# A change to a kernel

A Trainium2 kernel in Tile for eight cores. Each change is traced through the code before it is run; then its result is given, and at the end why.

## The inputs

From the reference program:

~~~python
kernel_name = 'mk_recurrent_d1_jaxref_r8_3e0b0f'
~~~

The reference program's inputs, by name, type and shape, before any split over the cores:

~~~text
L0_attn_x: bfloat16 [8, 512, 128]
L0_attn_Wq: bfloat16 [128, 128]
L0_attn_Wk: bfloat16 [128, 128]
L0_attn_Wv: bfloat16 [128, 128]
L0_attn_Wo: bfloat16 [128, 128]
L0_attn_compressibility: bfloat16 [16, 1, 1]
L0_attn_phase_threshold: bfloat16 [16, 1, 1]
L0_ffn_norm1_w: bfloat16 [128]
L0_ffn_norm2_w: bfloat16 [128]
L0_ffn_wq: bfloat16 [128, 128]
L0_ffn_wk: bfloat16 [128, 128]
L0_ffn_wv: bfloat16 [128, 128]
L0_ffn_wo: bfloat16 [128, 128]
L0_ffn_router_w: bfloat16 [128, 8]
L0_ffn_sh_gate: bfloat16 [128, 256]
L0_ffn_sh_up: bfloat16 [128, 256]
L0_ffn_sh_down: bfloat16 [256, 128]
L0_ffn_e_gate: bfloat16 [8, 128, 256]
L0_ffn_e_up: bfloat16 [8, 128, 256]
L0_ffn_e_down: bfloat16 [8, 256, 128]
~~~

## The kernel

This version passes the check below.

~~~python
import numpy as np
import ml_dtypes
import concourse.bass as bass
import concourse.tile as tile
from concourse import mybir
F32 = mybir.dt.float32
BF = mybir.dt.bfloat16
F16 = mybir.dt.float16
AF = mybir.ActivationFunctionType
OP = mybir.AluOpType
AX = mybir.AxisListType
RSQ8 = 8.0**-0.5
def input_shard_spec():
    return {"L0_attn_x": (("core_a", "core_b", "hbm"), None, None)}
def _consts():
    p = np.arange(128)
    ident = np.eye(128, dtype=np.float32)
    causal = (p[:, None] <= p[None, :]).astype(np.float32)
    rep = (p % 32) // 8
    maskB = np.stack([rep == 2, rep == 1, np.where(p % 32 // 2 == 12, -1.0, 0.0)], axis=1).astype(np.float32)
    maskA = (((p[:, None] % 32) // 16 == np.arange(2)[None, :]) & (p[:, None] % 16 < 8)).astype(np.float32)
    oneA = (((p[:, None] % 32) // 16 == np.arange(2)[None, :]) & (p[:, None] % 16 == 8)).astype(np.float32)
    iota = np.tile(np.arange(8, dtype=np.float32)[None, :], (128, 1))
    selA = np.zeros((16, 4, 128), np.float32)
    for g in range(2):
        for pp in range(128):
            i, b, r = pp // 32, (pp % 32) // 16, pp % 16
            h = 4 * i + 2 * g + b
            if r < 8:
                selA[h, 2 * g, pp] = 1.0
            elif r == 8:
                selA[h, 2 * g + 1, pp] = 1.0
    f32 = np.concatenate([maskB, maskA, oneA, iota, ident], axis=1).astype(np.float32)
    selE = np.zeros((8, 8, 128), np.float32)
    for e in range(8):
        selE[e, e, :] = 1.0
    bf = np.concatenate([ident, causal, causal], axis=1)
    b16 = ml_dtypes.bfloat16
    return f32, selA.reshape(16, 512), bf.astype(b16), selE.reshape(8, 1024).astype(b16)
def kernel(tc, ins, outs):
    nc = tc.nc
    out = outs[0]
    cf_np, sA_np, cb_np, sE_np = _consts()
    cf_d = nc.inline_tensor(cf_np, name="consts_f")
    sA_d = nc.inline_tensor(sA_np, name="consts_sa")
    cb_d = nc.inline_tensor(cb_np, name="consts_b")
    sE_d = nc.inline_tensor(sE_np, name="consts_se")
    I = {k[3:]: v[tuple(slice(None) for _ in v.shape)] for k, v in ins.items()}
    with (
        tc.sbuf_pool(name="cst", bufs=1) as cst,
        tc.sbuf_pool(name="wrk", bufs=2) as wrk,
        tc.psum_pool(name="pss", bufs=3) as pss,
        tc.psum_pool(name="psa", bufs=1) as psa,
    ):
        def sb(name, shape, dt=F32):
            return cst.tile(list(shape), dt, name=name)
        def ps2(dt=F32):
            return pss.tile([128, 2, 512 if dt == F32 else 1024], dt, tag="s", name="s")
        def bankof(tag, shape=(128, 512), dt=F32):
            return psa.tile(list(shape), dt, tag=tag, name=tag)
        x = sb("x", [128, 4, 128], BF)
        nc.sync.dma_start(out=x[:], in_=I["attn_x"][0].rearrange("(p t) d -> p t d", t=4))
        cb = sb("cb", cb_np.shape, BF)
        nc.scalar.dma_start(out=cb[:], in_=cb_d[:, :])
        wA = sb("wA", [128, 4, 128], BF)
        small = sb("small", [128, 4], BF)
        nc.scalar.dma_start(out=small[0:16, 2:3], in_=I["attn_compressibility"].rearrange("h a b -> h (a b)"))
        nc.sync.dma_start(out=wA[:, 0, :], in_=I["attn_Wq"][:, :])
        nc.scalar.dma_start(out=small[0:16, 3:4], in_=I["attn_phase_threshold"].rearrange("h a b -> h (a b)"))
        nc.sync.dma_start(out=wA[:, 1, :], in_=I["attn_Wk"][:, :])
        nc.scalar.preload_act_table_set("natural_log_exp_and_others")
        selA = sb("selA", [16, 512])
        nc.sync.dma_start(out=selA[:], in_=sA_d[:, :])
        cf = sb("cf", cf_np.shape)
        nc.sync.dma_start(out=cf[:], in_=cf_d[:, :])
        wB = sb("wB", [128, 4, 128], BF)
        nc.gpsimd.dma_start(out=wA[:, 2, :], in_=I["attn_Wv"][:, :])
        nc.gpsimd.dma_start(out=wB[:, 0, :], in_=I["ffn_wq"][:, :])
        nc.sync.dma_start(out=wB[:, 1, :], in_=I["ffn_wk"][:, :])
        nc.sync.dma_start(out=small[:, 0:1], in_=I["ffn_norm1_w"].unsqueeze(1))
        nc.sync.dma_start(out=wB[:, 2, :], in_=I["ffn_wv"][:, :])
        nc.sync.dma_start(out=wA[:, 3, :], in_=I["attn_Wo"][:, :])
        nc.sync.dma_start(out=wB[:, 3, :], in_=I["ffn_wo"][:, :])
        nc.sync.dma_start(out=small[:, 1:2], in_=I["ffn_norm2_w"].unsqueeze(1))
        rw = sb("rw", [128, 8], BF)
        nc.sync.dma_start(out=rw[:], in_=I["ffn_router_w"][:, :])
        selE = sb("selE", [8, 1024], BF)
        nc.sync.dma_start(out=selE[:], in_=sE_d[:, :])
        gw = sb("gw", [128, 9, 256], BF)
        uw = sb("uw", [128, 9, 256], BF)
        dw = sb("dw", [128, 9, 2, 128], BF)
        nc.sync.dma_start(out=gw[:, 8, :], in_=I["ffn_sh_gate"][:, :])
        nc.sync.dma_start(out=uw[:, 8, :], in_=I["ffn_sh_up"][:, :])
        nc.sync.dma_start(out=dw[:, 8], in_=I["ffn_sh_down"].rearrange("(f p) d -> p f d", p=128))
        for h in range(2):
            es = slice(4 * h, 4 * h + 4)
            nc.sync.dma_start(out=gw[:, es, :], in_=I["ffn_e_gate"][es].rearrange("e d f -> d e f"))
            nc.sync.dma_start(out=uw[:, es, :], in_=I["ffn_e_up"][es].rearrange("e d f -> d e f"))
            nc.sync.dma_start(
                out=dw[:, es].rearrange("p e f d -> p (e f) d"),
                in_=I["ffn_e_down"][es].rearrange("e (f p) d -> p (e f) d", p=128),
            )
        maskB, oneB, maskA, oneA, iota = cf[:, 0:2], cf[:, 2:3], cf[:, 3:5], cf[:, 5:7], cf[:, 7:15]
        identf = cf[:, 15:143]
        identb, causal = cb[:, 0:128], cb[:, 128:384]
        mhalf = sb("mhalf", [128, 2])
        nc.gpsimd.memset(mhalf[:], -0.5)
        wqA = sb("wqA", [128, 2, 128], BF)
        wkA = sb("wkA", [128, 2, 128], BF)
        nc.gpsimd.memset(wqA[:].bitcast(F32), 0.0)
        nc.gpsimd.memset(wkA[:].bitcast(F32), 0.0)
        vA = sb("vA", [128, 16, 2, 96], BF)
        vB = sb("vB", [128, 16, 2, 96], F16)
        for v in (vA, vB):
            nc.gpsimd.memset(v[:, :, :, 16:48].bitcast(F32), 0.0)
            for mh in range(2):
                nc.gpsimd.memset(v[:, :, mh, :].rearrange("p a (m c) -> p a m c", c=48)[:, :, :, 8:16], 1.0)
        st = sb("st", [128, 4, 6])
        mv = sb("mv", [128, 4, 2])
        for t in range(4):
            nc.vector.bn_stats(st[:, t, :], x[:, t, :])
        for t in range(4):
            nc.vector.bn_aggr(mv[:, t, :], st[:, t, :])
        vv = sb("vv", [128, 2, 4])
        nc.vector.tensor_scalar(vv[:, 0, :], mv[:, :, 1], 1e-5, None, op0=OP.add)
        nc.vector.tensor_scalar(vv[:, 1, :], mv[:, :, 1], 1.0 + 1e-6, 1e-11, op0=OP.mult, op1=OP.add)
        lv = sb("lv", [128, 2, 4])
        nc.scalar.activation(lv[:], vv[:], AF.Ln)
        rr = sb("rr", [128, 2, 4])
        nc.scalar.activation(rr[:], lv[:], AF.Exp, scale=-0.5)
        rA, rB = rr[:, 0, :], rr[:, 1, :]
        xn = sb("xn", [128, 4, 128], BF)
        hn = sb("hn", [128, 4, 128])
        xn32 = sb("xn32", [128, 4, 128])
        for t in range(4):
            nc.vector.tensor_scalar(xn[:, t, :], x[:, t, :], mv[:, t, 0:1], rA[:, t : t + 1], op0=OP.subtract, op1=OP.mult)
        sv = sb("sv", [16, 8])
        nc.scalar.activation(sv[:, 0:1], small[0:16, 2:3], AF.Abs)
        nc.scalar.activation(sv[:, 1:2], sv[:, 0:1], AF.Exp, scale=-1.0)
        nc.scalar.activation(sv[:, 2:3], sv[:, 1:2], AF.Ln, bias=1.0)
        nc.vector.tensor_scalar(sv[:, 3:4], small[0:16, 2:3], 0.0, 1e-6, op0=OP.max, op1=OP.add)
        nc.vector.tensor_tensor(sv[:, 4:5], sv[:, 2:3], sv[:, 3:4], op=OP.add)
        nc.vector.reciprocal(sv[:, 5:6], sv[:, 4:5])
        nc.vector.tensor_scalar(sv[:, 6:7], sv[:, 5:6], RSQ8, None, op0=OP.mult)
        nc.vector.scalar_tensor_tensor(sv[:, 7:8], small[0:16, 3:4], -1.0, sv[:, 5:6], op0=OP.mult, op1=OP.mult)
        ptw = ps2(BF)
        for n in range(2):
            nc.tensor.transpose(ptw[:, 0, 128 * n : 128 * n + 128], wA[:, n, :], identb)
        for n, dst in enumerate((wqA, wkA)):
            src = ptw[:, 0, 128 * n : 128 * n + 128].rearrange("p (i g c) -> p g i c", i=4, g=2)
            for g in range(2):
                d = dst[:, g, :].rearrange("p (c s) -> p c s", s=16)[:, :, 0:8]
                nc.scalar.activation(d, src[:, g].rearrange("p i (b d) -> p i b d", b=2), AF.Copy)
        pxt = ps2(BF)
        for t in range(4):
            nc.tensor.transpose(pxt[:, 0, 128 * t : 128 * t + 128], xn[:, t, :], identb)
        xT = sb("xT", [128, 512], BF)
        nc.scalar.activation(xT[:].rearrange("c (p t) -> c t p", t=4), pxt[:, 0, 0:512].rearrange("c (t p) -> c t p", t=4), AF.Copy)
        psc = ps2()
        for g in range(2):
            nc.tensor.matmul(psc[:, 0, 2 * g : 2 * g + 1], lhsT=selA[:, 256 * g : 256 * g + 128], rhs=sv[:, 6:7], start=True, stop=True)
            nc.tensor.matmul(psc[:, 0, 2 * g + 1 : 2 * g + 2], lhsT=selA[:, 256 * g + 128 : 256 * g + 256], rhs=sv[:, 7:8], start=True, stop=True)
        sbA = sb("sbA", [128, 4])
        nc.vector.tensor_copy(sbA[:], psc[:, 0, 0:4])
        nrm = sb("nrm", [128, 2])
        nc.gpsimd.tensor_copy(nrm[:, 0:1], small[:, 0:1])
        for t in range(4):
            nc.gpsimd.tensor_scalar(hn[:, t, :], x[:, t, :], mv[:, t, 0:1], rB[:, t : t + 1], op0=OP.subtract, op1=OP.mult)
        qA = sb("qA", [128, 2, 512], BF)
        kA = sb("kA", [128, 4, 512], BF)
        def projA(g):
            pq = ps2()
            nc.tensor.matmul(pq[:, 0, :], lhsT=wqA[:, g, :], rhs=xT[:], start=True, stop=True)
            nc.tensor.matmul(pq[:, 1, :], lhsT=wkA[:, g, :], rhs=xT[:], start=True, stop=True)
            nc.vector.tensor_scalar(qA[:, g, :], pq[:, 0, :], sbA[:, 2 * g : 2 * g + 1], sbA[:, 2 * g + 1 : 2 * g + 2], op0=OP.mult, op1=OP.add)
            for b in range(2):
                if b == 0 and g == 0:
                    nc.scalar.activation(kA[:, 2 * g + b, :], pq[:, 1, :], AF.Identity, bias=oneA[:, b : b + 1], scale=maskA[:, b : b + 1])
                else:
                    nc.vector.tensor_scalar(kA[:, 2 * g + b, :], pq[:, 1, :], maskA[:, b : b + 1], oneA[:, b : b + 1], op0=OP.mult, op1=OP.add)
        wvo = sb("wvo", [128, 2, 128], BF)
        hT = sb("hT", [128, 512], BF)
        hL = sb("hL", [128, 512], BF)
        wrep = sb("wrep", [128, 2, 4, 4, 4, 8], BF)
        nc.gpsimd.memset(wrep[:].rearrange("p n m i r d -> p (n m i) r d")[:, :, 3, :], 0.0)
        qkB = sb("qkB", [128, 2, 4, 512], BF)
        def wv_prep():
            ptv = ps2(BF)
            for n in range(2):
                nc.tensor.transpose(ptv[:, 0, 128 * n : 128 * n + 128], wA[:, 2 + n, :], identb)
            nc.vector.tensor_copy(wvo[:].rearrange("p n c -> p (n c)"), ptv[:, 0, 0:256])
        def h_prep():
            pht = ps2()
            for t in range(4):
                nc.tensor.transpose(pht[:, 0, 128 * t : 128 * t + 128], hn[:, t, :], identf)
            nc.vector.tensor_scalar(hT[:], pht[:, 0, :], nrm[:, 0:1], None, op0=OP.mult)
            nc.vector.scalar_tensor_tensor(hL[:], pht[:, 0, :], nrm[:, 0:1], hT[:], op0=OP.mult, op1=OP.subtract)
        def wrep_prep(n):
            for m in range(4):
                src = wB[:, n, :].rearrange("p (i m d) -> p m i d", i=4, m=4)[:, m]
                nc.gpsimd.tensor_copy(wrep[:, n, m, :, 0:3, :], src.unsqueeze(2).broadcast_to([128, 4, 3, 8]))
        def vproj(dst, parts, w):
            pv = ps2()
            for t in range(4):
                for n, lhs in enumerate(parts):
                    nc.tensor.matmul(pv[:, 0, 128 * t : 128 * t + 128], lhsT=lhs[:, 128 * t : 128 * t + 128], rhs=w, start=n == 0, stop=n == len(parts) - 1)
            src = pv[:, 0, :].rearrange("p (a h m c) -> p a h m c", a=16, h=2, m=2)
            for mh in range(2):
                d = dst[:, :, mh, :].rearrange("p a (m c) -> p a m c", c=48)[:, :, :, 0:8]
                nc.vector.tensor_copy(d, src[:, :, mh])
        def projB(m):
            pq = ps2()
            for n in range(2):
                w = wrep[:, n, m].rearrange("p i r d -> p (i r d)")
                nc.tensor.matmul(pq[:, n, :], lhsT=w, rhs=hT[:], start=True, stop=False)
                nc.tensor.matmul(pq[:, n, :], lhsT=w, rhs=hL[:], start=False, stop=True)
            hm = wrk.tile([128, 2, 512], BF, tag="hm", name="hm", bufs=2)
            nc.vector.tensor_scalar(hm[:, 0, :], pq[:, 0, :], maskB[:, 0:1], None, op0=OP.mult)
            nc.vector.tensor_scalar(hm[:, 1, :], pq[:, 1, :], maskB[:, 1:2], oneB, op0=OP.mult, op1=OP.add)
            nc.vector.tensor_tensor(qkB[:, :, m, :], pq[:], hm[:], op=OP.subtract)
        acc = {}
        def bank(key, tag):
            if key not in acc:
                acc[key] = bankof(tag)
            return acc[key]
        def vsl(v, kt, i, m):
            return v[:, kt * 4 + i, m // 2, 32 * (m % 2) : 32 * (m % 2) + 32]
        def s_B(hf, m, kp, p):
            ps = ps2()
            for k in range(2):
                kt = 2 * kp + k
                for j in range(2):
                    i = 2 * p + j
                    r = slice(32 * i, 32 * i + 32)
                    nc.tensor.matmul(ps[:, j, 256 * k : 256 * k + 256], lhsT=qkB[r, 1, m, 128 * kt : 128 * kt + 128], rhs=qkB[r, 0, m, 256 * hf : 256 * hf + 256], start=True, stop=True)
            return ps
        def act_B(hf, m, kp, p, ps):
            P = wrk.tile([128, 2, 2, 256], BF, tag="PB", name="PB", bufs=6)
            nc.scalar.activation(P[:].rearrange("p a b c -> p (a b c)"), ps[:].rearrange("p a b -> p (a b)"), AF.Exp, scale=RSQ8)
            return P
        def av_B(hf, m, kp, Ps):
            X = bank(("B", hf), "accB")
            for k in range(2):
                kt = 2 * kp + k
                first, last = (m % 2 == 0 and kt == 0), (m % 2 == 1 and kt == 3)
                for i in range(4):
                    nc.tensor.matmul(X[32 * i : 32 * i + 32, 256 * (m // 2) : 256 * (m // 2) + 256], lhsT=vsl(vB, kt, i, m), rhs=Ps[i // 2][:, i % 2, k, :], start=first, stop=last, skip_group_check=True)
        A_N = (512, 512, 256)
        A_D = (128, 256, 128)
        A_P = (((0, 0, 0, 512),), ((3, 0, 384, 128), (1, 128, 128, 384)), ((2, 0, 256, 256),))
        def s_A(m, p, kind):
            ps = ps2()
            for kt, c, q0, nq in A_P[kind]:
                for j in range(2):
                    i = 2 * p + j
                    r = slice(32 * i, 32 * i + 32)
                    nc.tensor.matmul(ps[:, j, c : c + nq], lhsT=kA[r, m, 128 * kt : 128 * kt + 128], rhs=qA[r, m // 2, q0 : q0 + nq], start=True, stop=True)
            return ps
        def act_A(m, p, kind, ps):
            n = A_N[kind]
            T = wrk.tile([128, 2, 512], F32, tag="T", name="T", bufs=12)
            nc.scalar.activation(T[:, :, 0:n], ps[:, :, 0:n], AF.Sigmoid, scale=2.0)
            return T
        def dve_A(m, p, kind, T):
            n, nd = A_N[kind], A_D[kind]
            P = wrk.tile([128, 2, 512], BF, tag="PA", name="PA", bufs=12)
            nc.vector.scalar_tensor_tensor(P[:, :, 0:n], T[:, :, 0:n], -1.0, T[:, :, 0:n], op0=OP.add, op1=OP.mult)
            mk = causal[:, 0:nd].unsqueeze(1).broadcast_to([128, 2, nd])
            nc.gpsimd.tensor_tensor(P[:, :, 0:nd], P[:, :, 0:nd], mk, op=OP.mult)
            return P
        def av_A(m, p, kind, P):
            X = bank(("A", m // 2), "accA")
            for kt, c, q0, nq in A_P[kind]:
                first = m % 2 == 0 and kt == 0
                last = m % 2 == 1 and kt == 2
                for j in range(2):
                    i = 2 * p + j
                    nc.tensor.matmul(X[32 * i : 32 * i + 32, q0 : q0 + nq], lhsT=vsl(vA, kt, i, m), rhs=P[:, j, c : c + nq], start=first, stop=last, skip_group_check=True)
        ZA = sb("ZA", [128, 16, 32], F16)
        sA = sb("sA", [128, 512])
        def finish_A(mh):
            X = bank(("A", mh), "accA")
            TX = wrk.tile([128, 16, 2, 16], F32, tag="TX", name="TX", bufs=2)
            nc.vector.transpose(TX[:].rearrange("p a b c -> p (a b c)"), X[:])
            rd = wrk.tile([128, 16, 2], F32, tag="rd", name="rd", bufs=2)
            nc.vector.tensor_scalar(rd[:], TX[:, :, :, 8], -2.5e-7, None, op0=OP.add)
            nc.vector.reciprocal(rd[:], rd[:])
            zz = ZA[:].rearrange("p a (h m d) -> p a h m d", h=2, m=2)[:, :, mh]
            nc.vector.tensor_tensor(zz, TX[:, :, :, 0:8], rd[:].unsqueeze(3).broadcast_to([128, 16, 2, 8]), op=OP.mult)
        def post_A():
            ctxA = sb("ctxA", [128, 512], F16)
            nc.vector.transpose(ctxA[:], ZA[:].rearrange("p a b -> p (a b)"))
            cv = ctxA[:].rearrange("c (p t) -> c t p", t=4)
            pa = bankof("accA")
            for t in range(4):
                nc.tensor.matmul(pa[:, 128 * t : 128 * t + 128], lhsT=cv[:, t, :], rhs=wvo[:, 1, :], start=True, stop=True)
            nc.vector.tensor_copy(sA[:], pa[:])
        X2 = sb("X2", [128, 512])
        h2b = sb("h2b", [128, 512], BF)
        xe = sb("xe", [128, 8, 512], BF)
        def chain(hf):
            def w(name, shape, dt=F32):
                return wrk.tile(list(shape), dt, tag=name, name=name, bufs=2)
            hs = slice(256 * hf, 256 * hf + 256)
            cs = [slice(256 * hf + 128 * t, 256 * hf + 128 * t + 128) for t in range(2)]
            ctx, X = w("ctxB", [128, 256], F16), bank(("B", hf), "accB")
            TX = w("TXB", [128, 2, 8, 2, 16])
            nc.vector.transpose(TX[:].rearrange("p h a b c -> p (h a b c)"), X[:])
            rd = w("rdB", [128, 2, 8, 2])
            nc.vector.reciprocal(rd[:], TX[:, :, :, :, 8])
            Z = w("ZB", [128, 8, 32], F16)
            for mh in range(2):
                zz = Z[:].rearrange("p a (h m d) -> p a h m d", h=2, m=2)[:, :, mh]
                nc.vector.tensor_tensor(zz, TX[:, mh, :, :, 0:8], rd[:, mh].unsqueeze(3).broadcast_to([128, 8, 2, 8]), op=OP.mult)
            nc.vector.transpose(ctx[:], Z[:].rearrange("p a b -> p (a b)"))
            yield
            px = bankof("accA")
            for t in range(2):
                nc.tensor.matmul(px[:, 128 * t : 128 * t + 128], lhsT=ctx[:, 128 * t : 128 * t + 128], rhs=wB[:, 3, :], start=True, stop=True)
            nc.vector.tensor_tensor(X2[:, hs], px[:, 0:256], xn32[:].rearrange("p t d -> p (t d)")[:, hs], op=OP.add)
            ms, junk, r2 = w("ms", [128, 2]), w("junk", [128, 256]), w("r2", [128, 2])
            for t in range(2):
                nc.vector.scalar_tensor_tensor(junk[:, 128 * t : 128 * t + 128], X2[:, cs[t]], 1.0 / 128, X2[:, cs[t]], op0=OP.mult, op1=OP.mult, accum_out=ms[:, t : t + 1])
            nc.vector.tensor_scalar(ms[:], ms[:], 1e-6, None, op0=OP.add)
            nc.gpsimd.tensor_tensor(r2[:], ms[:], mhalf[:], op=OP.pow)
            yield
            h2, ph2 = w("h2", [128, 256]), bankof("accA")
            for t in range(2):
                c = slice(128 * t, 128 * t + 128)
                nc.vector.tensor_scalar(h2[:, c], X2[:, cs[t]], r2[:, t : t + 1], None, op0=OP.mult)
                nc.tensor.transpose(ph2[:, c], h2[:, c], identf)
            h2l = w("h2l", [128, 256], BF)
            nc.vector.tensor_scalar(h2b[:, hs], ph2[:, 0:256], nrm[:, 1:2], None, op0=OP.mult)
            nc.vector.scalar_tensor_tensor(h2l[:], ph2[:, 0:256], nrm[:, 1:2], h2b[:, hs], op0=OP.mult, op1=OP.subtract)
            yield
            pl = bankof("accA", (128, 2, 8))
            for t in range(2):
                nc.tensor.matmul(pl[:, t, :], lhsT=h2b[:, cs[t]], rhs=rw[:], start=True, stop=False)
                nc.tensor.matmul(pl[:, t, :], lhsT=h2l[:, 128 * t : 128 * t + 128], rhs=rw[:], start=False, stop=True)
            lg, mx, ix = w("lg", [128, 2, 8]), w("mx", [128, 2, 8]), w("ix", [128, 2, 8], mybir.dt.uint32)
            nc.vector.tensor_copy(lg[:], pl[:])
            for t in range(2):
                nc.vector.max(mx[:, t, :], lg[:, t, :])
            ee, th = w("ee", [128, 2, 8]), w("th", [128, 2, 8])
            nc.vector.tensor_tensor(ee[:], mx[:], mx[:, :, 0:1].broadcast_to([128, 2, 8]), op=OP.subtract)
            nc.scalar.activation(th[:], ee[:], AF.Tanh, scale=0.5)
            for t in range(2):
                nc.vector.max_index(ix[:, t, :], mx[:, t, :], lg[:, t, :])
            ixf = w("ixf", [128, 2, 2])
            nc.vector.tensor_copy(ixf[:], ix[:, :, 0:2])
            oh = w("oh", [128, 2, 2, 8])
            io = iota.unsqueeze(1).broadcast_to([128, 2, 8])
            for k in range(2):
                nc.vector.tensor_tensor(oh[:, k], io, ixf[:, :, k : k + 1].broadcast_to([128, 2, 8]), op=OP.is_equal)
            yield
            om, sm, dd, u = w("om", [128, 2, 8]), w("sm", [128, 2]), w("dd", [128, 2]), w("u", [128, 2])
            nc.vector.tensor_scalar(om[:], th[:], -1.0, 1.0, op0=OP.mult, op1=OP.add)
            nc.vector.reciprocal(om[:], om[:])
            nc.vector.scalar_tensor_tensor(om[:], th[:], 1.0, om[:], op0=OP.add, op1=OP.mult)
            nc.vector.reduce_sum(sm[:], om[:], axis=AX.X)
            nc.vector.reciprocal(sm[:], sm[:])
            nc.vector.scalar_tensor_tensor(dd[:], om[:, :, 1], -1.0, sm[:], op0=OP.add, op1=OP.mult)
            nc.scalar.activation(u[:], dd[:], AF.Tanh, scale=-0.5)
            w12 = w("w12", [128, 2, 2])
            nc.vector.tensor_scalar(w12[:, :, 0], u[:], 0.5, 0.5, op0=OP.mult, op1=OP.add)
            nc.vector.tensor_scalar(w12[:, :, 1], u[:], -0.5, 0.5, op0=OP.mult, op1=OP.add)
            for k in range(2):
                nc.vector.tensor_tensor(oh[:, k], oh[:, k], w12[:, :, k : k + 1].broadcast_to([128, 2, 8]), op=OP.mult)
            cmb = w("cmb", [128, 2, 8], BF)
            nc.vector.tensor_tensor(cmb[:], oh[:, 0], oh[:, 1], op=OP.add)
            yield
            pct, cT = bankof("accA", (128, 1024), BF), w("cT", [8, 256], BF)
            for t in range(2):
                nc.tensor.transpose(pct[0:8, 128 * t : 128 * t + 128], cmb[:, t, :], identb)
            nc.vector.tensor_copy(cT[:], pct[0:8, 0:256])
            for g in range(2):
                yield
                pc = ps2()
                for k in range(4):
                    e = 4 * g + k
                    nc.tensor.matmul(pc[:, k // 2, 256 * (k % 2) : 256 * (k % 2) + 256], lhsT=selE[:, 128 * e : 128 * e + 128], rhs=cT[:], start=True, stop=True)
                pcv = pc[:].rearrange("p a (b n) -> p (a b) n", b=2)
                nc.vector.tensor_tensor(xe[:, 4 * g : 4 * g + 4, hs], pcv, h2b[:, hs].unsqueeze(1).broadcast_to([128, 4, 256]), op=OP.mult)
        units = [("A", m, p, kind) for m in range(4) for kind in range(3) for p in range(2)]
        units += [("B", hf, m, kp, p) for hf in range(2) for m in range(4) for kp in range(2) for p in range(2)]
        n_A = 24
        def a_due(n):
            ready = 12.0 + 0.96 * n + 2.5 * (n > 8) + 2.5 * (n > 14)
            return int(1 + ((ready - 9.5) / 0.76 if ready < 29 else n_A + (ready - 29) / 0.9))
        every = [sb(f"every{h}", [128, 8, 256], BF) for h in range(2)]
        mine = [sb(f"mine{h}", [128, 256], BF) for h in range(2)]
        eorder = [8] + list(range(8))
        xf = x[:].rearrange("p t d -> p (t d)")
        ov = out.rearrange("r (p t) d -> p r t d", t=4)
        with tc.manual_schedule():
            projA(0)
            todo = {}
            def at(step, f, *a):
                todo.setdefault(step, []).append((f, a))
            at(0, wrep_prep, 0)
            at(1, wrep_prep, 1)
            at(1, wv_prep)
            at(3, vproj, vA, (xT,), wvo[:, 0, :])
            at(5, h_prep)
            at(7, projA, 1)
            at(9, projB, 0)
            at(11, vproj, vB, (hT, hL), wB[:, 2, :])
            at(15, projB, 1)
            at(27, projB, 2)
            at(31, projB, 3)
            def pool_misc():
                nc.gpsimd.tensor_copy(nrm[:, 1:2], small[:, 1:2])
                for t in range(4):
                    nc.gpsimd.tensor_scalar(xn32[:, t, :], x[:, t, :], mv[:, t, 0:1], rA[:, t : t + 1], op0=OP.subtract, op1=OP.mult)
            at(26, pool_misc)
            ch = [chain(0), chain(1)]
            def step_chain(hf):
                next(ch[hf], None)
            b1 = n_A + 16
            for k, s in enumerate((0, 3, 6, 8, 10, 12, 13, 14)):
                at(b1 + s + 1, step_chain, 0)
            state = {}
            dq = []
            def s_of(n):
                if n < len(units):
                    u = units[n]
                    state[n] = (s_A if u[0] == "A" else s_B)(*u[1:])
            last_a = max(a_due(n | 1) for n in range(n_A))
            for n in range(n_A):
                due = a_due(n | 1)
                def go(n=n):
                    av_A(*units[n][1:], state.pop(("P", n)))
                    if n == 11:
                        finish_A(0)
                    if n == 23:
                        finish_A(1)
                        post_A()
                at(due, go)
            s_of(0)
            s_of(1)
            for n in range(len(units)):
                s_of(n + 2)
                u = units[n]
                if u[0] == "A":
                    T = act_A(*u[1:], state.pop(n))
                    state["P", n] = dve_A(*u[1:], T)
                else:
                    state["P", n] = act_B(*u[1:], state.pop(n))
                    if u[4]:
                        at(n + 1, av_B, *u[1:4], (state.pop(("P", n - 1)), state.pop(("P", n))))
                for f, a in todo.pop(n, []):
                    f(*a)
            for k in sorted(todo):
                for f, a in todo[k]:
                    f(*a)
            with tc.collective(replica_groups=[list(range(8))], shared_outs=[every[0][:], every[1][:]], sems=2) as cc:
                def down(hf, py, hh, e, first, last):
                    for f in range(2):
                        for tt in range(2):
                            nc.tensor.matmul(py[:, 128 * tt : 128 * tt + 128], lhsT=hh[:, 256 * f + 128 * tt : 256 * f + 128 * tt + 128], rhs=dw[:, e, f, :], start=first and f == 0 and tt == 0, stop=last and f == 1, skip_group_check=True)
                def final(hf, py):
                    hs = slice(256 * hf, 256 * hf + 256)
                    fin = wrk.tile([128, 256], F32, tag="fin", name="fin")
                    nc.vector.tensor_tensor(fin[:], py[:, 0:256], X2[:, hs], op=OP.add)
                    gg = wrk.tile([128, 256], F32, tag="gg", name="gg")
                    nc.scalar.activation(gg[:], fin[:], AF.Silu)
                    nc.vector.tensor_tensor(gg[:], gg[:], sA[:, hs], op=OP.mult)
                    nc.vector.tensor_tensor(mine[hf][:], gg[:], xf[:, hs], op=OP.add)
                    cc.remote_dma_broadcast_einops(every[hf][:], mine[hf][:], remote_sem=cc.sems[hf], repeat="R p f -> S p R f")
                pend = []
                step_chain(1)
                chain_at = {0: 1, 1: 1, 3: 1, 4: 1, 6: 1, 7: 2, 8: 1}
                for k in range(18):
                    hf, n = divmod(k, 9)
                    e = eorder[n]
                    hs = slice(256 * hf, 256 * hf + 256)
                    if n == 0:
                        py = bankof("accB" if hf == 0 else "accA")
                    pr = ps2()
                    pg, pu = pr[:, 0, :], pr[:, 1, :]
                    src = h2b[:, hs] if e == 8 else xe[:, e, hs]
                    for f in range(2):
                        nc.tensor.matmul(pg[:, 256 * f : 256 * f + 256], lhsT=gw[:, e, 128 * f : 128 * f + 128], rhs=h2b[:, hs], start=True, stop=True)
                    for f in range(2):
                        nc.tensor.matmul(pu[:, 256 * f : 256 * f + 256], lhsT=uw[:, e, 128 * f : 128 * f + 128], rhs=src, start=True, stop=True)
                    sg = wrk.tile([128, 512], BF, tag="sg", name="sg", bufs=4)
                    nc.scalar.activation(sg[:], pg, AF.Silu)
                    hh = wrk.tile([128, 512], BF, tag="hh", name="hh", bufs=4)
                    nc.vector.tensor_tensor(hh[:], pu, sg[:], op=OP.mult)
                    pend.append((down, (hf, py, hh, e, n == 0, n == 8)))
                    if n == 8:
                        pend.append((final, (hf, py)))
                    while len(pend) > 2:
                        f_, a_ = pend.pop(0)
                        f_(*a_)
                    for _ in range(chain_at.get(k, 0)):
                        step_chain(1)
                for f_, a_ in pend:
                    f_(*a_)
                for hf in range(2):
                    cc.wait_inc(cc.sems[hf], 16, acquire=[every[hf][:]])
                    for q in range(2):
                        (nc.sync, nc.scalar)[q].dma_start(out=ov[:, 4 * q : 4 * q + 4, 2 * hf : 2 * hf + 2, :], in_=every[hf][:, 4 * q : 4 * q + 4, :].rearrange("p r (t d) -> p r t d", t=2))
~~~

## The check

Each version is built for the chip and then run in the instruction-level simulator with its race detector on. The run must end, and the outputs must be finite and agree with the reference within bounds. A version can fail by a data race, a semaphore race, a deadlock, NaN or inf, wrong values, a read of memory that it has not written, or a refusal by the build. The simulator fills memory that was never written with NaN and refuses most reads of bytes that still belong to an earlier tile. Tile gives a tile its slot at its first write; tiles of one tag take their slots in the order in which the code first writes them, while other ready work may be reordered; a deadlock over slots is found when the kernel is built.

## Change 1, to the kernel above

~~~diff
--- before.py
+++ after.py
@@ -21,22 +21,18 @@
     maskA = (((p[:, None] % 32) // 16 == np.arange(2)[None, :]) & (p[:, None] % 16 < 8)).astype(np.float32)
     oneA = (((p[:, None] % 32) // 16 == np.arange(2)[None, :]) & (p[:, None] % 16 == 8)).astype(np.float32)
     iota = np.tile(np.arange(8, dtype=np.float32)[None, :], (128, 1))
-    selA = np.zeros((16, 4, 128), np.float32)
+    selA = np.zeros((16, 2, 128), np.float32)
     for g in range(2):
         for pp in range(128):
-            i, b, r = pp // 32, (pp % 32) // 16, pp % 16
-            h = 4 * i + 2 * g + b
-            if r < 8:
-                selA[h, 2 * g, pp] = 1.0
-            elif r == 8:
-                selA[h, 2 * g + 1, pp] = 1.0
-    f32 = np.concatenate([maskB, maskA, oneA, iota, ident], axis=1).astype(np.float32)
+            selA[4 * (pp // 32) + 2 * g + (pp % 32) // 16, g, pp] = 1.0
+    rowA = np.stack([p % 16 < 8, p % 16 == 8] * 2, axis=1)
+    f32 = np.concatenate([maskB, maskA, oneA, iota, rowA, ident], axis=1).astype(np.float32)
     selE = np.zeros((8, 8, 128), np.float32)
     for e in range(8):
         selE[e, e, :] = 1.0
     bf = np.concatenate([ident, causal, causal], axis=1)
     b16 = ml_dtypes.bfloat16
-    return f32, selA.reshape(16, 512), bf.astype(b16), selE.reshape(8, 1024).astype(b16)
+    return f32, selA.reshape(16, 256), bf.astype(b16), selE.reshape(8, 1024).astype(b16)
 def kernel(tc, ins, outs):
     nc = tc.nc
     out = outs[0]
@@ -69,7 +65,7 @@
         nc.scalar.dma_start(out=small[0:16, 3:4], in_=I["attn_phase_threshold"].rearrange("h a b -> h (a b)"))
         nc.sync.dma_start(out=wA[:, 1, :], in_=I["attn_Wk"][:, :])
         nc.scalar.preload_act_table_set("natural_log_exp_and_others")
-        selA = sb("selA", [16, 512])
+        selA = sb("selA", [16, 256])
         nc.sync.dma_start(out=selA[:], in_=sA_d[:, :])
         cf = sb("cf", cf_np.shape)
         nc.sync.dma_start(out=cf[:], in_=cf_d[:, :])
@@ -101,7 +97,7 @@
                 in_=I["ffn_e_down"][es].rearrange("e (f p) d -> p (e f) d", p=128),
             )
         maskB, oneB, maskA, oneA, iota = cf[:, 0:2], cf[:, 2:3], cf[:, 3:5], cf[:, 5:7], cf[:, 7:15]
-        identf = cf[:, 15:143]
+        rowA, identf = cf[:, 15:19], cf[:, 19:147]
         identb, causal = cb[:, 0:128], cb[:, 128:384]
         mhalf = sb("mhalf", [128, 2])
         nc.gpsimd.memset(mhalf[:], -0.5)
@@ -151,33 +147,34 @@
             for g in range(2):
                 d = dst[:, g, :].rearrange("p (c s) -> p c s", s=16)[:, :, 0:8]
                 nc.scalar.activation(d, src[:, g].rearrange("p i (b d) -> p i b d", b=2), AF.Copy)
+        psc = bankof("accB")
+        for g in range(2):
+            nc.tensor.matmul(psc[:, 2 * g : 2 * g + 2], lhsT=selA[:, 128 * g : 128 * g + 128], rhs=sv[:, 6:8], start=True, stop=True)
+        sbA = sb("sbA", [128, 4])
+        nc.vector.tensor_tensor(sbA[:], psc[:, 0:4], rowA, op=OP.mult)
         pxt = ps2(BF)
         for t in range(4):
             nc.tensor.transpose(pxt[:, 0, 128 * t : 128 * t + 128], xn[:, t, :], identb)
         xT = sb("xT", [128, 512], BF)
+        nc.scalar.preload_act_table_set("sigmoid_and_others")
         nc.scalar.activation(xT[:].rearrange("c (p t) -> c t p", t=4), pxt[:, 0, 0:512].rearrange("c (t p) -> c t p", t=4), AF.Copy)
-        psc = ps2()
-        for g in range(2):
-            nc.tensor.matmul(psc[:, 0, 2 * g : 2 * g + 1], lhsT=selA[:, 256 * g : 256 * g + 128], rhs=sv[:, 6:7], start=True, stop=True)
-            nc.tensor.matmul(psc[:, 0, 2 * g + 1 : 2 * g + 2], lhsT=selA[:, 256 * g + 128 : 256 * g + 256], rhs=sv[:, 7:8], start=True, stop=True)
-        sbA = sb("sbA", [128, 4])
-        nc.vector.tensor_copy(sbA[:], psc[:, 0, 0:4])
         nrm = sb("nrm", [128, 2])
         nc.gpsimd.tensor_copy(nrm[:, 0:1], small[:, 0:1])
         for t in range(4):
             nc.gpsimd.tensor_scalar(hn[:, t, :], x[:, t, :], mv[:, t, 0:1], rB[:, t : t + 1], op0=OP.subtract, op1=OP.mult)
         qA = sb("qA", [128, 2, 512], BF)
         kA = sb("kA", [128, 4, 512], BF)
-        def projA(g):
-            pq = ps2()
-            nc.tensor.matmul(pq[:, 0, :], lhsT=wqA[:, g, :], rhs=xT[:], start=True, stop=True)
-            nc.tensor.matmul(pq[:, 1, :], lhsT=wkA[:, g, :], rhs=xT[:], start=True, stop=True)
-            nc.vector.tensor_scalar(qA[:, g, :], pq[:, 0, :], sbA[:, 2 * g : 2 * g + 1], sbA[:, 2 * g + 1 : 2 * g + 2], op0=OP.mult, op1=OP.add)
+        def projA(g, tq, tk):
+            pq = bankof(tq)
+            nc.tensor.matmul(pq[:], lhsT=wqA[:, g, :], rhs=xT[:], start=True, stop=True)
+            pk = bankof(tk)
+            nc.tensor.matmul(pk[:], lhsT=wkA[:, g, :], rhs=xT[:], start=True, stop=True)
+            nc.vector.tensor_scalar(qA[:, g, :], pq[:], sbA[:, 2 * g : 2 * g + 1], sbA[:, 2 * g + 1 : 2 * g + 2], op0=OP.mult, op1=OP.add)
             for b in range(2):
                 if b == 0 and g == 0:
-                    nc.scalar.activation(kA[:, 2 * g + b, :], pq[:, 1, :], AF.Identity, bias=oneA[:, b : b + 1], scale=maskA[:, b : b + 1])
+                    nc.scalar.activation(kA[:, 2 * g + b, :], pk[:], AF.Identity, bias=oneA[:, b : b + 1], scale=maskA[:, b : b + 1])
                 else:
-                    nc.vector.tensor_scalar(kA[:, 2 * g + b, :], pq[:, 1, :], maskA[:, b : b + 1], oneA[:, b : b + 1], op0=OP.mult, op1=OP.add)
+                    nc.vector.tensor_scalar(kA[:, 2 * g + b, :], pk[:], maskA[:, b : b + 1], oneA[:, b : b + 1], op0=OP.mult, op1=OP.add)
         wvo = sb("wvo", [128, 2, 128], BF)
         hT = sb("hT", [128, 512], BF)
         hL = sb("hL", [128, 512], BF)
@@ -185,39 +182,40 @@
         nc.gpsimd.memset(wrep[:].rearrange("p n m i r d -> p (n m i) r d")[:, :, 3, :], 0.0)
         qkB = sb("qkB", [128, 2, 4, 512], BF)
         def wv_prep():
-            ptv = ps2(BF)
+            ptv = bankof("accA", (128, 1024), BF)
             for n in range(2):
-                nc.tensor.transpose(ptv[:, 0, 128 * n : 128 * n + 128], wA[:, 2 + n, :], identb)
-            nc.vector.tensor_copy(wvo[:].rearrange("p n c -> p (n c)"), ptv[:, 0, 0:256])
+                nc.tensor.transpose(ptv[:, 128 * n : 128 * n + 128], wA[:, 2 + n, :], identb)
+            nc.vector.tensor_copy(wvo[:].rearrange("p n c -> p (n c)"), ptv[:, 0:256])
         def h_prep():
-            pht = ps2()
+            pht = bankof("accB")
             for t in range(4):
-                nc.tensor.transpose(pht[:, 0, 128 * t : 128 * t + 128], hn[:, t, :], identf)
-            nc.vector.tensor_scalar(hT[:], pht[:, 0, :], nrm[:, 0:1], None, op0=OP.mult)
-            nc.vector.scalar_tensor_tensor(hL[:], pht[:, 0, :], nrm[:, 0:1], hT[:], op0=OP.mult, op1=OP.subtract)
+                nc.tensor.transpose(pht[:, 128 * t : 128 * t + 128], hn[:, t, :], identf)
+            nc.vector.tensor_scalar(hT[:], pht[:], nrm[:, 0:1], None, op0=OP.mult)
+            nc.vector.scalar_tensor_tensor(hL[:], pht[:], nrm[:, 0:1], hT[:], op0=OP.mult, op1=OP.subtract)
         def wrep_prep(n):
             for m in range(4):
                 src = wB[:, n, :].rearrange("p (i m d) -> p m i d", i=4, m=4)[:, m]
                 nc.gpsimd.tensor_copy(wrep[:, n, m, :, 0:3, :], src.unsqueeze(2).broadcast_to([128, 4, 3, 8]))
-        def vproj(dst, parts, w):
-            pv = ps2()
+        def vproj(dst, parts, w, tag):
+            pv = bankof(tag)
             for t in range(4):
                 for n, lhs in enumerate(parts):
-                    nc.tensor.matmul(pv[:, 0, 128 * t : 128 * t + 128], lhsT=lhs[:, 128 * t : 128 * t + 128], rhs=w, start=n == 0, stop=n == len(parts) - 1)
-            src = pv[:, 0, :].rearrange("p (a h m c) -> p a h m c", a=16, h=2, m=2)
+                    nc.tensor.matmul(pv[:, 128 * t : 128 * t + 128], lhsT=lhs[:, 128 * t : 128 * t + 128], rhs=w, start=n == 0, stop=n == len(parts) - 1)
+            src = pv[:].rearrange("p (a h m c) -> p a h m c", a=16, h=2, m=2)
             for mh in range(2):
                 d = dst[:, :, mh, :].rearrange("p a (m c) -> p a m c", c=48)[:, :, :, 0:8]
                 nc.vector.tensor_copy(d, src[:, :, mh])
-        def projB(m):
-            pq = ps2()
-            for n in range(2):
-                w = wrep[:, n, m].rearrange("p i r d -> p (i r d)")
-                nc.tensor.matmul(pq[:, n, :], lhsT=w, rhs=hT[:], start=True, stop=False)
-                nc.tensor.matmul(pq[:, n, :], lhsT=w, rhs=hL[:], start=False, stop=True)
-            hm = wrk.tile([128, 2, 512], BF, tag="hm", name="hm", bufs=2)
-            nc.vector.tensor_scalar(hm[:, 0, :], pq[:, 0, :], maskB[:, 0:1], None, op0=OP.mult)
-            nc.vector.tensor_scalar(hm[:, 1, :], pq[:, 1, :], maskB[:, 1:2], oneB, op0=OP.mult, op1=OP.add)
-            nc.vector.tensor_tensor(qkB[:, :, m, :], pq[:], hm[:], op=OP.subtract)
+        def projB(n, m, tag):
+            pq = bankof(tag)
+            w = wrep[:, n, m].rearrange("p i r d -> p (i r d)")
+            nc.tensor.matmul(pq[:], lhsT=w, rhs=hT[:], start=True, stop=False)
+            nc.tensor.matmul(pq[:], lhsT=w, rhs=hL[:], start=False, stop=True)
+            hm = wrk.tile([128, 512], BF, tag="hm", name="hm", bufs=2)
+            if n == 0:
+                nc.vector.tensor_scalar(hm[:], pq[:], maskB[:, 0:1], None, op0=OP.mult)
+            else:
+                nc.vector.tensor_scalar(hm[:], pq[:], maskB[:, 1:2], oneB, op0=OP.mult, op1=OP.add)
+            nc.vector.tensor_tensor(qkB[:, n, m, :], pq[:], hm[:], op=OP.subtract)
         acc = {}
         def bank(key, tag):
             if key not in acc:
@@ -314,7 +312,7 @@
                 nc.vector.tensor_tensor(zz, TX[:, mh, :, :, 0:8], rd[:, mh].unsqueeze(3).broadcast_to([128, 8, 2, 8]), op=OP.mult)
             nc.vector.transpose(ctx[:], Z[:].rearrange("p a b -> p (a b)"))
             yield
-            px = bankof("accA")
+            px = bankof("accB")
             for t in range(2):
                 nc.tensor.matmul(px[:, 128 * t : 128 * t + 128], lhsT=ctx[:, 128 * t : 128 * t + 128], rhs=wB[:, 3, :], start=True, stop=True)
             nc.vector.tensor_tensor(X2[:, hs], px[:, 0:256], xn32[:].rearrange("p t d -> p (t d)")[:, hs], op=OP.add)
@@ -324,7 +322,7 @@
             nc.vector.tensor_scalar(ms[:], ms[:], 1e-6, None, op0=OP.add)
             nc.gpsimd.tensor_tensor(r2[:], ms[:], mhalf[:], op=OP.pow)
             yield
-            h2, ph2 = w("h2", [128, 256]), bankof("accA")
+            h2, ph2 = w("h2", [128, 256]), bankof("accB")
             for t in range(2):
                 c = slice(128 * t, 128 * t + 128)
                 nc.vector.tensor_scalar(h2[:, c], X2[:, cs[t]], r2[:, t : t + 1], None, op0=OP.mult)
@@ -333,7 +331,7 @@
             nc.vector.tensor_scalar(h2b[:, hs], ph2[:, 0:256], nrm[:, 1:2], None, op0=OP.mult)
             nc.vector.scalar_tensor_tensor(h2l[:], ph2[:, 0:256], nrm[:, 1:2], h2b[:, hs], op0=OP.mult, op1=OP.subtract)
             yield
-            pl = bankof("accA", (128, 2, 8))
+            pl = bankof("accB", (128, 2, 8))
             for t in range(2):
                 nc.tensor.matmul(pl[:, t, :], lhsT=h2b[:, cs[t]], rhs=rw[:], start=True, stop=False)
                 nc.tensor.matmul(pl[:, t, :], lhsT=h2l[:, 128 * t : 128 * t + 128], rhs=rw[:], start=False, stop=True)
@@ -369,7 +367,7 @@
             cmb = w("cmb", [128, 2, 8], BF)
             nc.vector.tensor_tensor(cmb[:], oh[:, 0], oh[:, 1], op=OP.add)
             yield
-            pct, cT = bankof("accA", (128, 1024), BF), w("cT", [8, 256], BF)
+            pct, cT = bankof("accB", (128, 1024), BF), w("cT", [8, 256], BF)
             for t in range(2):
                 nc.tensor.transpose(pct[0:8, 128 * t : 128 * t + 128], cmb[:, t, :], identb)
             nc.vector.tensor_copy(cT[:], pct[0:8, 0:256])
@@ -381,61 +379,60 @@
                     nc.tensor.matmul(pc[:, k // 2, 256 * (k % 2) : 256 * (k % 2) + 256], lhsT=selE[:, 128 * e : 128 * e + 128], rhs=cT[:], start=True, stop=True)
                 pcv = pc[:].rearrange("p a (b n) -> p (a b) n", b=2)
                 nc.vector.tensor_tensor(xe[:, 4 * g : 4 * g + 4, hs], pcv, h2b[:, hs].unsqueeze(1).broadcast_to([128, 4, 256]), op=OP.mult)
-        units = [("A", m, p, kind) for m in range(4) for kind in range(3) for p in range(2)]
-        units += [("B", hf, m, kp, p) for hf in range(2) for m in range(4) for kp in range(2) for p in range(2)]
-        n_A = 24
-        def a_due(n):
-            ready = 12.0 + 0.96 * n + 2.5 * (n > 8) + 2.5 * (n > 14)
-            return int(1 + ((ready - 9.5) / 0.76 if ready < 29 else n_A + (ready - 29) / 0.9))
         every = [sb(f"every{h}", [128, 8, 256], BF) for h in range(2)]
         mine = [sb(f"mine{h}", [128, 256], BF) for h in range(2)]
         eorder = [8] + list(range(8))
         xf = x[:].rearrange("p t d -> p (t d)")
         ov = out.rearrange("r (p t) d -> p r t d", t=4)
+        units = []
+        for g in range(2):
+            units += [("A", m, p, kind) for m in (2 * g, 2 * g + 1) for kind in range(3) for p in range(2)]
+            units += [("B", g, m, kp, p) for m in range(4) for kp in range(2) for p in range(2)]
         with tc.manual_schedule():
-            projA(0)
+            projA(0, "accB", "accA")
             todo = {}
             def at(step, f, *a):
                 todo.setdefault(step, []).append((f, a))
-            at(0, wrep_prep, 0)
-            at(1, wrep_prep, 1)
-            at(1, wv_prep)
-            at(3, vproj, vA, (xT,), wvo[:, 0, :])
-            at(5, h_prep)
-            at(7, projA, 1)
-            at(9, projB, 0)
-            at(11, vproj, vB, (hT, hL), wB[:, 2, :])
-            at(15, projB, 1)
-            at(27, projB, 2)
-            at(31, projB, 3)
             def pool_misc():
                 nc.gpsimd.tensor_copy(nrm[:, 1:2], small[:, 1:2])
                 for t in range(4):
                     nc.gpsimd.tensor_scalar(xn32[:, t, :], x[:, t, :], mv[:, t, 0:1], rA[:, t : t + 1], op0=OP.subtract, op1=OP.mult)
-            at(26, pool_misc)
             ch = [chain(0), chain(1)]
             def step_chain(hf):
                 next(ch[hf], None)
-            b1 = n_A + 16
-            for k, s in enumerate((0, 3, 6, 8, 10, 12, 13, 14)):
-                at(b1 + s + 1, step_chain, 0)
+            def flush_A(n0):
+                for n in (n0, n0 + 1):
+                    av_A(*units[n][1:], state.pop(("P", n)))
+            at(0, wrep_prep, 0)
+            at(0, wrep_prep, 1)
+            at(1, h_prep)
+            at(2, projB, 0, 0, "accA")
+            at(3, projB, 1, 0, "accB")
+            at(5, projB, 0, 1, "accA")
+            at(6, projB, 1, 1, "accB")
+            at(8, vproj, vB, (hT, hL), wB[:, 2, :], "accB")
+            at(9, wv_prep)
+            at(11, projB, 0, 2, "accA")
+            at(12, projB, 1, 2, "accA")
+            at(14, projB, 0, 3, "accA")
+            at(16, projB, 1, 3, "accA")
+            at(18, vproj, vA, (xT,), wvo[:, 0, :], "accA")
+            at(19, pool_misc)
+            for k, stp in enumerate((20, 21, 22, 23, 24, 25)):
+                at(stp, flush_A, 2 * k)
+            at(25, finish_A, 0)
+            at(26, projA, 1, "accA", "accA")
+            for k, stp in enumerate((29, 32, 35, 37, 39, 40, 41, 42)):
+                at(stp, step_chain, 0)
+            for k, stp in enumerate((43, 45, 47, 48, 50, 52)):
+                at(stp, flush_A, 28 + 2 * k)
+            at(52, finish_A, 1)
+            at(53, post_A)
             state = {}
-            dq = []
             def s_of(n):
                 if n < len(units):
                     u = units[n]
                     state[n] = (s_A if u[0] == "A" else s_B)(*u[1:])
-            last_a = max(a_due(n | 1) for n in range(n_A))
-            for n in range(n_A):
-                due = a_due(n | 1)
-                def go(n=n):
-                    av_A(*units[n][1:], state.pop(("P", n)))
-                    if n == 11:
-                        finish_A(0)
-                    if n == 23:
-                        finish_A(1)
-                        post_A()
-                at(due, go)
             s_of(0)
             s_of(1)
             for n in range(len(units)):
@@ -448,7 +445,7 @@
                     state["P", n] = act_B(*u[1:], state.pop(n))
                     if u[4]:
                         at(n + 1, av_B, *u[1:4], (state.pop(("P", n - 1)), state.pop(("P", n))))
-                for f, a in todo.pop(n, []):
+                for f, a in sorted(todo.pop(n, []), key=lambda z: z[0] is not av_B):
                     f(*a)
             for k in sorted(todo):
                 for f, a in todo[k]:
@@ -469,13 +466,13 @@
                     cc.remote_dma_broadcast_einops(every[hf][:], mine[hf][:], remote_sem=cc.sems[hf], repeat="R p f -> S p R f")
                 pend = []
                 step_chain(1)
-                chain_at = {0: 1, 1: 1, 3: 1, 4: 1, 6: 1, 7: 2, 8: 1}
+                chain_at = {2: 1, 4: 1, 5: 1, 7: 1, 8: 2, 9: 2}
                 for k in range(18):
                     hf, n = divmod(k, 9)
                     e = eorder[n]
                     hs = slice(256 * hf, 256 * hf + 256)
                     if n == 0:
-                        py = bankof("accB" if hf == 0 else "accA")
+                        py = bankof("accA" if hf == 0 else "accB")
                     pr = ps2()
                     pg, pu = pr[:, 0, :], pr[:, 1, :]
                     src = h2b[:, hs] if e == 8 else xe[:, e, hs]
~~~

### Trace

1. The diff, hunk by hunk.
- `_consts`: `selA` shrinks to [16, 2, 128]; the four-column `rowA` enters `cf` before `ident`.
- `selA` tile becomes [16, 256]; `identf` moves to `cf[:, 19:147]`.
- `psc` moves to tag accB and before the xn transposes; `sbA` is now a product with `rowA`. One more table preload.
- `projA(g, tq, tk)` takes two one-bank tiles instead of one `ps2()`.
- `wv_prep`, `h_prep`, `vproj` and `projB(n, m, tag)` use psa banks; `hm` is [128, 512].
- `chain`: px, ph2, pl and pct go to accB.
- `units` becomes A m=0,1; B hf=0; A m=2,3; B hf=1. `a_due` goes, and a new `at` table arrives.
- `todo` entries are sorted with `av_B` first.
- `chain_at` changes; `py` takes accA for hf=0 and accB for hf=1.

2. Constants. The widths before `rowA` are 2+1+2+2+8 = 15, so `rowA` is 15:19 and `identf` 19:147. For pp=40, g=1: i=1, b=0, head 4+2+0 = 6, as the old formula gives. `psc[:, 2g:2g+2]` holds scale and phase of that head. `rowA` columns 0 and 2 keep r<8, and columns 1 and 3 keep r==8. The old matrix had the same zeros elsewhere, so `sbA` keeps its values. The product takes one PSUM and one SBUF input on VectorE, which the Trainium skill's page "PSUM — Partial Sum Buffer" allows.

3. PSUM space. pss holds 3 × 2 banks and psa holds 2, total 8. `bankof("accA", (128, 1024), BF)` is 2048 bytes, one bank. `hm` shrinks, and no other SBUF tile grows noticeably.

4. Order of accB. psc is read by `sbA`; then come pq of `projA(0)`, pht at step 1, `projB(1, 0)` at 3, `projB(1, 1)` at 6 and vproj vB at 8. `av_B` for units 12 and 13 runs at 14 and first writes `bank(("B", 0))`. Its last pair, 26 and 27, runs at 28. `chain(0)` reads it at 29, then uses px at 32, ph2 at 35, pl at 37 and pct at 40. `bank(("B", 1))` is first written at 42, for units 40 and 41. No second accB tile is written between the first and last access of another.

5. Order of accA. pk of `projA(0)`, projB at 2 and 5, ptv at 9, projB at 11, 12, 14 and 16, and vproj vA at 18 come first. `flush_A` runs from 20 to 25 into `bank(("A", 0))`, and `finish_A(0)` stands after the flush at 25 because the sort is stable. `projA(1)` follows at 26. The second flush runs from 43 to 52, `finish_A(1)` at 52 and `post_A` at 53. `py` for hf=0 comes after the loop. These phases are disjoint too.

6. Does `projA(1, "accA", "accA")` lock itself? Both tiles want the single slot. In the code, `nc.tensor.matmul(pk[:], ...)` stands before the reader `nc.vector.tensor_scalar(qA[:, g, :], pq[:], ...)`. The matmul into pk must wait for that reader. The reader is on VectorE and needs pq and `sbA` only, not pk. TensorE holds at the pk matmul while VectorE goes on, so there is no cycle between the queues. Other ready work may pass the waiting write at build, although how `manual_schedule` treats it is not printed. A small chance of a deadlock stays here.

7. Are A's score operands ready? Group 0 has 2·3·2 = 12 A units, 0 to 11, then 4·2·2 = 16 B units, 12 to 27. So `units[28] = ("A", 2, 0, 0)`. Unit 0 needs `qA[:, 0]` and `kA[:, 0]`, which `projA(0, ...)` writes before the loop.

8. Are B's score operands ready? `s_of(n + 2)` emits unit 12 at n=10, and projB for m=0 ran at 2 and 3. Unit 16 (m=1) is emitted at n=14, after 5 and 6. Unit 20 (m=2) is emitted at n=18, after 11 and 12. Unit 24 (m=3) is emitted at n=22, after 14 and 16. Each producer precedes its reader.

9. The same count for unit 28. The loop body at n=26 begins with `s_of(n + 2)`, that is `s_A(2, 0, 0)`. It issues matmuls with `lhsT=kA[r, m, ...]` at m=2 and `rhs=qA[r, m // 2, q0 : q0 + nq]` at index 1. Then `act_B` runs for unit 26. Only after that does `for f, a in sorted(todo.pop(n, []), ...)` call what `at(26, projA, 1, "accA", "accA")` registered. The writer therefore stands behind the reader in the same trip.

10. Does anything else fill those bytes earlier? `projA(0)` writes `qA[:, 0]`, `kA[:, 0]` and `kA[:, 1]`. There is no memset of `qA` or `kA`; the memsets cover `wqA`, `wkA`, `vA`, `vB`, `wrep` and `mhalf`. Slices `qA[:, 1]` and `kA[:, 2]` have no writer at all before the unit 28 matmuls.

11. Could a dependency put `projA(1)` first? Dependencies follow the code's order: a read followed by a write makes the write wait. The later `tensor_scalar` writes to `qA[:, 1]` and `kA[:, 2]` are held behind the matmul. The matmuls of `projA(1)` also sit later on TensorE's queue, and matmuls keep program order there per the Trainium skill's page "TensorE: Matmul & The Clock Gate". So no schedule repairs it. Before the change, unit 12 (m=2) was emitted at n=10 with `at(7, projA, 1)`, three trips earlier. Unit 29, emitted at n=27, is after the writer; unit 28 is the exposed one.

12. Remaining places. PA has 12 buffers: units 0 to 11 fill them, flushes end at 25, and the next PA is written at 28. `vB` (step 8) precedes `av_B` at 14, and `vA` (18) precedes the flush at 20. `chain(1)` calls number 1 before the loop, then 2, 3, 4, 5 at k=2, 4, 5, 7, then 6 and 7 at k=8, and 8 at k=9. pct of call 6 precedes the first write of `py` on accB, which is popped after k=9. `h2b` for hf=1 exists from k=4, and `xe` for e=0 from k=8, before k=10.

13. Weighing. The only certain fault is the read of `qA[:, 1]` and `kA[:, 2]` by unit 28 at trip 26, before their first write. The shared accA slot inside `projA(1)` is a possible build deadlock, but no cycle shows in the printed lines. The forecast is a stop on never-written SBUF at those matmuls.

Verdict before the run: it reads memory that it has not written, or goes out of bounds (chance of passing: 3 in 100).

### Result

The version read memory that it had not written, or went out of bounds.

~~~text
concourse.bass_interp.WorkerFailure: Worker process crashed during simulation: 1 (exit code 1), 2 (exit code 1), 3 (exit code 1), 4 (exit code 1), 5 (exit code 1), 6 (exit code 1), 7 (exit code 1), 8 (exit code 1)
Worker 1 raised RuntimeError: Attempt to read data for sbuf tensor kA_220 (id: 36) accessed memory that's uninitialized
(The other workers' errors are in this exception's `raised`, and on stderr.)
~~~

## Trying a fix

Step 9 found this fault. `kA_220` is `kA`: `s_A(2, 0, 0)`, traced at trip 26, reads `kA[:, 2]` before `projA(1, ...)` writes it. Registering at 25, after `finish_A`, supplies both slices in time. The slices of `qkB`, `vA` and `vB` have no such slip.

~~~diff
--- before.py
+++ after.py
@@ -422,5 +422,5 @@
                 at(stp, flush_A, 2 * k)
             at(25, finish_A, 0)
-            at(26, projA, 1, "accA", "accA")
+            at(25, projA, 1, "accA", "accA")
             for k, stp in enumerate((29, 32, 35, 37, 39, 40, 41, 42)):
                 at(stp, step_chain, 0)
~~~

Trip 25 now runs the last flush, `finish_A(0)` and then `projA(1)`, since the sort is stable. Unit 28 is traced at the start of trip 26, so its operands are written. The accA tiles still follow one another, and their shared slot passed the build in the failing run. `bank(("A", 1))` first appears at 43. The remaining risk is a second fault hidden until now, in values or in the later chain; the recount finds none. Chance of passing: 88 in 100.

The patched version passed the check.

The run confirms that the patched version passes with `projA(1, "accA", "accA")` registered at 25; it was not run on a chip. The patch cures the fault: the writers now stand before unit 28's matmuls in the code. No part of the change is given up, and no wait is added beyond those that the order of the accesses brings. The printed lines show no other place to mend.

## Why change 1 failed

The checker refuses a read of never-written SBUF, and a read coded before its write gets no wait on that write; the write is held behind the read instead. Before the change `at(7, projA, 1)` stood three trips ahead of unit 12's scores, emitted at n=10. A chip would be harmed: without such a refusal it would compute unit 28's scores from whatever bytes lie there and carry them through `act_A` and `av_A` (not run).

The trace in hindsight. The forecast was right, and by the real cause. Step 9 decided it; steps 10 and 11 closed the other writers and a reordering. Step 6 left open a build deadlock because "how `manual_schedule` treats it is not printed". The failing version reached simulation, and the patched version keeps both accA tiles in `projA` and passes, so that doubt is settled for these builds. The places that step 12 goes through stand unchanged in the patched version.

To carry over. When work units are reordered in a loop that issues scores two trips ahead, compare the trip of each producer of score operands with its first consumer's unit number minus two, and check whether the lookahead call stands before the producer calls within the same trip.
